# A change to a kernel

A Trainium2 kernel in raw Bass for eight cores. Each change is traced through the code before it is run; then its result is given, and at the end why.

## The inputs

From the reference program:

~~~python
kernel_name = 'mk_macaron_d2_jaxref_r8_1ef8f4'
~~~

The reference program's inputs, by name, type and shape, before any split over the cores:

~~~text
L0_attn_x: float32 [16, 512, 128]
L0_attn_in_proj_w: float32 [384, 128]
L0_attn_in_proj_b: float32 [384]
L0_attn_out_proj_w: float32 [128, 128]
L0_attn_out_proj_b: float32 [128]
L0_ffn_Wq: float32 [128, 128]
L0_ffn_Wk: float32 [128, 128]
L0_ffn_Wv: float32 [128, 128]
L0_ffn_Wo: float32 [128, 128]
L0_ffn_Wff: float32 [128, 128]
L1_attn_ln1_w: float32 [128]
L1_attn_ln1_b: float32 [128]
L1_attn_wq: float32 [128, 128]
L1_attn_bq: float32 [128]
L1_attn_wk: float32 [128, 128]
L1_attn_bk: float32 [128]
L1_attn_wv: float32 [128, 128]
L1_attn_bv: float32 [128]
L1_attn_wo: float32 [128, 128]
L1_attn_bo: float32 [128]
L1_attn_ln2_w: float32 [128]
L1_attn_ln2_b: float32 [128]
L1_attn_fc_w: float32 [128, 512]
L1_attn_fc_b: float32 [512]
L1_attn_proj_w: float32 [512, 128]
L1_attn_proj_b: float32 [128]
L1_ffn_w_gate: float32 [352, 128]
L1_ffn_w_up: float32 [352, 128]
L1_ffn_w_down: float32 [128, 352]
~~~

## The kernel

This version passes the check below. Parts that the changes do not touch are left out, as marked.

~~~python
from contextlib import ExitStack
import numpy as np
import concourse.bass as bass
from concourse import mybir
from concourse.alu_op_type import AluOpType as ALU
ACT = mybir.ActivationFunctionType
AX = mybir.AxisListType
F32 = mybir.dt.float32
BF16 = mybir.dt.bfloat16
U32 = mybir.dt.uint32
CORES = 8
P = 128
BATCHES, SEQ, D = 16, 512, 128
NB = BATCHES // CORES
NT = SEQ // P
H, DH = 16, 8
HG = 4
NG = H // HG
# ... lines 19 to 99 left out
    f_max:3.51-58 f_invert:3.6 f_max:3.59-63 f_invert:3.7 f_x:2.0 q_stats:0 wo:3 q_apply:0 scales_x:0.0-2 ff:3
    round_x:0.0-3 f_x:3.0
"""
STAGE1_PE = """
    f_xT:0 f_q:0 f_k:0 f_v:0 a_weights:0 w4:0.0-2 f_xT:1 f_q:1 f_k:1 f_v:1 f_scores:0.0-14 f_av:0.0-1 f_scores:0.15-21
    f_av:0.2-3 f_scores:0.22-30 f_av:0.4-5 f_scores:0.31-38 f_av:0.6-7 f_scores:0.39-45 f_av:0.8-9 f_scores:0.46-54
    f_av:0.10-11 f_scores:0.55-62 f_av:0.12-13 f_scores:0.63 f_scores:1.0-5 f_av:0.14-15 f_scores:1.6-11 wo:0
    f_scores:1.12-15 f_av:1.0-1 zT:0 f_scores:1.16-19 ff:0 f_scores:1.20-21 f_av:1.2 f_scores:1.22-23 f_av:1.3
    f_scores:1.24-30 a_xT:0 f_av:1.4 f_scores:1.31 a_q:0 a_k:0 f_scores:1.32 f_av:1.5 f_scores:1.33-36 f_av:1.6
    f_scores:1.37-40 f_av:1.7 f_scores:1.41-45 f_av:1.8 f_scores:1.46-48 f_av:1.9 f_scores:1.49-56 f_av:1.10
    f_scores:1.57-58 f_av:1.11 f_scores:1.59-61 a_max:0.0-9 f_scores:1.62-63 a_max:0.10 f_av:1.12 a_max:0.11-14
    f_av:1.13 a_max:0.15-17 mT:0.0 f_av:1.14-15 a_max:0.18-20 wo:1 a_max:0.21 a_scores:0.0-3 zT:1 ff:1 a_scores:0.4-6
    mT:0.1 a_max:0.22 a_scores:0.7-9 a_max:0.23-28 a_v:0 a_scores:0.10-13 a_av:0.0 a_scores:0.14-15 a_av:0.1
    a_scores:0.16-18 a_av:0.2 a_scores:0.19 a_max:0.29-30 a_av:0.3 a_xT:1 a_max:0.31-33 a_q:1 a_max:0.34-35 mT:0.2
    a_k:1 a_max:0.36 a_av:0.4 a_max:0.37-41 a_av:0.5 a_scores:0.20-23 a_av:0.6 a_scores:0.24 a_av:0.7 a_max:0.42-43
    a_scores:0.25-27 a_av:0.8 a_scores:0.28-29 mT:0.3 uT:0.0-1 a_v:1 a_av:0.9-11 a_scores:0.30-31 uT:0.2
    a_scores:0.32-39 a_av:0.12 a_max:1.0-7 a_av:0.13 a_max:1.8-12 a_av:0.14 a_max:1.13-14 a_av:0.15 a_max:1.15-17
    mT:1.0 a_max:1.18-21 uT:0.3 a_max:1.22-24 cT:0 a_max:1.25 mT:1.1 a_max:1.26-28 a_wo:0 a_scores:1.0-8 a_max:1.29-30
    a_av:1.0 a_scores:1.9 a_max:1.31-33 f_xT:2 a_max:1.34 a_scores:1.10-11 f_q:2 f_k:2 mT:1.2 a_scores:1.12-15
    a_av:1.1 a_scores:1.16 a_max:1.35 a_scores:1.17-18 a_max:1.36-37 a_av:1.2 a_max:1.38-40 a_av:1.3 a_max:1.41-43
    uT:1.0 a_scores:1.19-21 a_av:1.4 a_scores:1.22-25 mT:1.3 a_scores:1.26-28 a_av:1.5 a_scores:1.29 a_av:1.6-7 f_v:2
    uT:1.1 a_scores:1.30-37 a_av:1.8 a_scores:1.38-39 a_av:1.9-10 f_scores:2.0-4 a_av:1.11 f_scores:2.5-6 a_av:1.12
    uT:1.2 f_scores:2.7 a_av:1.13 f_scores:2.8-9 a_av:1.14 f_scores:2.10 a_av:1.15 f_scores:2.11-14 f_av:2.0 uT:1.3
    f_av:2.1 cT:1 f_scores:2.15-19 a_wo:1 f_scores:2.20-21 f_av:2.2-3 f_scores:2.22-29 f_av:2.4-5 f_scores:2.30-37
    f_av:2.6 f_xT:3 f_av:2.7 f_scores:2.38 f_q:3 f_k:3 f_scores:2.39 f_v:3 f_scores:2.40-45 f_av:2.8-9
    f_scores:2.46-54 f_av:2.10 f_scores:2.55-56 f_av:2.11 f_scores:2.57-62 f_av:2.12 f_scores:2.63 f_av:2.13
    f_scores:3.0-6 f_av:2.14 f_scores:3.7-8 f_av:2.15 f_scores:3.9-12 wo:2 f_scores:3.13-14 f_av:3.0 zT:2
    f_scores:3.15-17 f_av:3.1 ff:2 f_scores:3.18-20 f_av:3.2-3 f_scores:3.21-30 f_av:3.4-5 f_scores:3.31-38 f_av:3.6
    f_scores:3.39 f_av:3.7 f_scores:3.40-46 f_av:3.8-9 f_scores:3.47-54 f_av:3.10 f_scores:3.55-57 f_av:3.11
# ... lines 129 to 134 stand in the diff
STAGE2_POOL = """
    q_scale:1 divide_x:1 divide_h:0.0 scale_x:1 divide_h:0.1-2 scale_h:0.0 divide_h:0.3 scale_h:0.1-2 divide_h:1.0
    scale_h:0.3 scale_h:1.0 divide_h:1.1-2 l_scale:0.0 scale_h:1.1 divide_h:1.3 scale_h:1.2-3 l_scale:0.1 l_scale:1.0
    features:0.0-1 l_scale:1.1 features:0.2 features:0.3 dprod:0 mult1:0.2 qn:0 features:1.0-1 features:1.2
    features:1.3 dprod:1 mult1:1.2 qn:1 l_scale:0.2 x_plus:0 l_scale:1.2 q_scale:2 divide_x:2 x_plus:1 scale_x:2
    q_scale:3 divide_x:3 divide_h:2.0-1 scale_x:3 scale_h:2.0 divide_h:2.2-3 scale_h:2.1-2 divide_h:3.0 scale_h:2.3
    divide_h:3.1-2 scale_h:3.0-1 divide_h:3.3 scale_h:3.2-3
"""
STAGE2_ACT = """
    silu:0.0-2 magic:0.0 silu:0.3 magic:0.1 q_xT:1 magic:0.2 hT:0.0 silu:1.0 hT:0.1 magic:0.3 silu:1.1 hT:0.2 silu:1.2
    magic:1.0 hT:0.3 silu:1.3 magic:1.1-2 hT:1.0 magic:1.3 hT:1.1-3 z:0 zT:0 project:0.0-3 z:1 zT:1 project:1.0-3
    attT:0 z2:0 z2T:0 gelu:0.0-1 attT:1 gelu:0.2-3 z2:1 z2T:1 gelu:1.0-3 q_xT:2 silu:2.0-2 magic:2.0 silu:2.3
    magic:2.1 q_xT:3 magic:2.2 silu:3.0 hT:2.0-1 magic:2.3 silu:3.1-2 magic:3.0 silu:3.3 hT:2.2 magic:3.1 hT:2.3
    magic:3.2 hT:3.0-1 magic:3.3 hT:3.2-3
"""
STAGE2_DVE = """
    q_stats:1 q_apply:1 scales_x:1.0 scales_x:1.1 scales_x:1.2 h:0.0 h_max:0.0 h_over:0.0 h_inv:0.0 round_x:1.0
    round_x:1.1 round_x:1.2 round_x:1.3 h:0.1 h_max:0.1 h_over:0.1 h_inv:0.1 bias:0 operands:0 h_exponent:0.0 h:0.2
    h_max:0.2 h_shift:0.0 h_over:0.2 h_round:0.0 h_inv:0.2 h_exponent:0.1 h:0.3 h_max:0.3 h_shift:0.1 h_over:0.3
    h_round:0.1 h_inv:0.3 h_exponent:0.2 h_shift:0.2 h_round:0.2 h:1.0 h_max:1.0 h_over:1.0 h_inv:1.0 h_exponent:0.3
    h_shift:0.3 h_round:0.3 h:1.1 h_max:1.1 h_over:1.1 h_inv:1.1 h_exponent:1.0 h:1.2 h_max:1.2 h_shift:1.0 h_over:1.2
    h_round:1.0 h_inv:1.2 q_x:0 l_stats:0 h_exponent:1.1 h:1.3 h_max:1.3 h_shift:1.1 h_over:1.3 h_round:1.1 h_inv:1.3
    l_apply:0 h_exponent:1.2 h_shift:1.2 h_round:1.2 h_exponent:1.3 h_shift:1.3 h_round:1.3 z_stats:0 shift:0.1 q_x:1
    l_stats:1 l_apply:1 z_stats:1 shift:1.1 mult1:0.1 ksum:0 mult1:0.0 sum1:0.1 sum1:0.0 mult1:0.3 den:0.0 den:0.1
    den:0.2 sum1:0.3 sum1:0.2 mult2:0.1 mult2:0.0 mult2:0.3 mult2:0.2 mult1:1.1 ksum:1 mult1:1.0 sum1:1.1 sum1:1.0
    x1:0 x1_stats:0 mult1:1.3 den:1.0 den:1.1 den:1.2 sum1:1.3 sum1:1.2 mult2:1.1 mult2:1.0 mult2:1.3 mult2:1.2
    shift:0.2 x1:1 x1_stats:1 shift:1.2 l_x:0 q_stats:2 q_apply:2 scales_x:2.0 scales_x:2.1 scales_x:2.2 round_x:2.0
    round_x:2.1 round_x:2.2 round_x:2.3 l_x:1 q_stats:3 h:2.0 h_max:2.0 h_over:2.0 h_inv:2.0 q_apply:3 scales_x:3.0
    scales_x:3.1 scales_x:3.2 h:2.1 h_max:2.1 h_over:2.1 h_inv:2.1 round_x:3.0 round_x:3.1 round_x:3.2 round_x:3.3
# ... lines 164 to 191 left out
def macaron(nc,
# ... lines 193 to 197 left out
    with ExitStack() as ctx:
        x = ctx.enter_context(nc.sbuf_tensor("x", [P, NB * NT * D], F32))
# ... lines 200 to 204 left out
        x_loaded = [ctx.enter_context(nc.semaphore(f"x_loaded{i}")) for i in range(NB)]
        ident_done, consts = (ctx.enter_context(nc.semaphore(name)) for name in ("ident_done", "consts"))
        with nc.Block() as block:
            @block.sync
            def _(sp):
                for i in range(NB):
# ... lines 211 to 241 left out
def attention_layers(nc, env, qx, ffn_weights, attn_weights, fp4_weights, wT, wdT, x_loaded):
# ... lines 243 to 245 left out
    with ExitStack() as ctx:
        def sb(name, shape, dt=F32):
            return ctx.enter_context(nc.sbuf_tensor(name, shape, dt))
# ... lines 249 to 254 left out
        def bank(step, n, i=0):
            return ps_ring[:, banks[step, n, i], :]
        qs, ks = ([sb(f"{name}{i}", [P, H, SEQ], BF16) for i in range(NB)] for name in ("qs", "ks"))
# ... lines 258 to 261 left out
        scr_q = nc.dram_tensor("scratch_q", (NB, PARTS, P, SEQ), BF16, kind="Internal").ap()
        scr_k = nc.dram_tensor("scratch_k", (NB, DH, PARTS, H, SEQ), BF16, kind="Internal").ap()
# ... lines 264 to 277 left out
        f_v = [sb(f"f_v{i}", [P, NT, H, DH]) for i in range(2)]
# ... lines 279 to 301 left out
        a_va = [sb(f"a_va{i}", [P, NT, H * EW + VW - EW]) for i in range(NB)]
# ... lines 303 to 322 left out
        stacked = [[sem(f"stacked{i}_{c}") for c in range(len(STACK_HEADS))] for i in range(NB)]
        w4 = fp4_weight_buffers(ctx, nc, used, [a_pt[name][i][:, :, :].rearrange("p j t -> p (j t)")[:, 0:COLS]
                                                for name, i in (("A", 0), ("A", 1), ("B", 0))])
        def xcols(n, tile=0, tiles=1):
            first = (n % NB) * NT * D + tile * D
            return slice(first, first + tiles * D)
        def stack_use(layer, n):
            return 2 if layer == "a" else 1 + 2 * (n // NB)
# ... lines 331 to 334 left out
        def _(sp):
# ... lines 336 to 349 left out
            def rows_of_minus_one():
                sp.wait_ge(minus_done, 1)
                sp.wait_ge(padded, 2 * NB)
                for t in ks:
                    sp.dma_start(t[MROW:P, :, :], minus[:, :].unsqueeze(1).broadcast_to([PARTS, H, SEQ])).then_inc(minus_rows, 16)
            def spill(layer, n, p):
                b = n % NB
# ... lines 357 to 361 left out
            def stack(layer, n, p, c):
                b = n % NB
                if c == 0:
                    for w in "qk":
                        sp.wait_ge(spilled[w], SPILLED[w] * (p + 1))
                    if layer == "f" and n < NB:
# ... lines 368 to 370 left out
                    elif n >= NB:
# ... lines 372 to 379 left out
                sp.dma_start(qs[b][0:SROWS, heads, :].rearrange("p h t -> p (h t)"),
                             q_src.unsqueeze(1).broadcast_to([PARTS * DH, PARTS, width])).then_inc(stacked[b][c], 16)
# ... lines 382 to 400 left out
        def _(pool):
            pool.memset(minus[:, :].bitcast(U32), MINUS_ONES).then_inc(minus_done, 1)
            w4_zero(pool, w4)
            def later_constants():
# ... lines 405 to 410 left out
                for va in a_va:
                    pool.memset(va[:, :, :], 1.0).then_inc(va_ones, 1)
# ... lines 413 to 430 left out
            def scale_values(n, q):
# ... lines 432 to 438 left out
                pool.tensor_tensor(f_vs[q][:, :, :, g * DH:(g + 1) * DH],
                                   f_v[n % 2][:, 2 * half:2 * half + 2, g * HG:(g + 1) * HG, :],
                                   f_inv[:, b, :, :, :].broadcast_to([P, 2, HG, DH]), ALU.mult).then_inc(f_vs_done, 1)
# ... lines 442 to 498 left out
        def _(act):
            act.wait_ge(consts, CONSTS)
            act.activation(warm[:, :], neg_half[:, :], ACT.Exp)
            def f_exps(n, r):
# ... lines 503 to 506 left out
                act.activation(pt[q % NBUF][:, j, i * SEQ:(i + 1) * SEQ], bank("f_scores", n, r), ACT.Exp,
                               bias=f_negmax[:, r % 16:r % 16 + 1],
                               accum_out=f_sums[:, q % NBUF, i, j:j + 1]).then_inc(f_exp_done, 1)
            def f_first_part(n, w):
# ... lines 511 to 514 left out
                act.activation(parts[w][:, 0, :], bank(f"f_{w}", n), ACT.Copy,
                               scale=FFN_SCALE if w == "q" else 1.0).then_inc(part1[w], 1)
            def turned_x(p):
# ... lines 518 to 520 left out
                src = bank("f_xT", F_PASS.index(p)) if p in F_PASS else bank("a_xT", A_PASS.index(p))
                act.activation(xnT[:, :], src, ACT.Copy).then_inc(xT_done, 1)
            def q_turned_x():
                act.wait_ge(qx["T_pe"], 1)
                act.activation(qx["T0"][:, :], bank("q_xT", 0), ACT.Copy).then_inc(qx["T_done"], 1)
            def f_values(n):
# ... lines 527 to 529 left out
                act.activation(f_v[n % 2][:, :, :, :].rearrange("p t h d -> p (t h d)"), bank("f_v", n),
# ... lines 531 to 536 left out
            def f_turned_z(n):
# ... lines 538 to 540 left out
                act.activation(f_zT[:, :], bank("zT", n), ACT.Copy).then_inc(f_zT_done, 1)
# ... lines 542 to 549 left out
            def a_first_part(n, w):
# ... lines 551 to 554 left out
                act.activation(parts[w][:, 0, :], bank(f"a_{w}", n), ACT.Identity,
                               bias=(a_bq if w == "q" else a_bk)[:, 0:1]).then_inc(part1[w], 1)
            def a_exps(n, sl):
# ... lines 558 to 565 left out
                act.activation(buffers[gi % len(buffers)][:, first:first + heads, :].rearrange("p j t -> p (j t)"),
                               bank("a_scores", n, sl), ACT.Exp, scale=ATT_SCALE).then_inc(a_exp_done, 1)
            def a_turned_max(n, g):
# ... lines 569 to 572 left out
                act.activation(a_mrows[g % 2][:, :], bank("mT", n, g).bitcast(BF16)[0:PARTS * HG, 0:SEQ],
# ... lines 574 to 580 left out
            def a_turned_context(n):
# ... lines 582 to 584 left out
                act.activation(a_cxT[:, :], bank("cT", n), ACT.Copy).then_inc(a_cT_done, 1)
# ... lines 586 to 617 left out
        def _(dve):
# ... lines 619 to 628 left out
            def f_stats(n):
                if n < NB:
                    dve.wait_ge(x_loaded[n], 16)
                else:
                    dve.wait_ge(a_x_updated, n - NB + 1)
# ... lines 634 to 656 left out
            def f_first_rest(n, w):
# ... lines 658 to 661 left out
                dve.scalar_tensor_tensor(out=rest[w][:, :], in0=bank(f"f_{w}", n), scalar=FFN_SCALE if w == "q" else 1.0,
                                         in1=parts[w][:, 0, :], op0=ALU.mult, op1=ALU.subtract).then_inc(rest_done[w], 1)
                second_part(p, w)
            def f_maxima(n, r):
                dve.wait_ge(f_sc_pe, 64 * n + r + 1)
                dve.tensor_reduce(f_negmax[:, r % 16:r % 16 + 1], bank("f_scores", n, r), AX.X, ALU.max,
# ... lines 668 to 681 left out
            def f_z_of(n):
# ... lines 683 to 685 left out
                dve.tensor_copy(f_z[:, :, :], bank("wo", n).rearrange("p (t d) -> p t d", d=D)).then_inc(f_z_done[0], 1)
                dve.wait_ge(f_z_done[0], n + 1)
                f_squares(n, 0, f_z)
            def f_z2_of(n):
# ... lines 690 to 693 left out
                for t in range(NT):
                    last = dve.tensor_scalar(f_z2[:, t, :], bank("ff", n)[:, t * D:(t + 1) * D], f_rn[:, 0, t:t + 1], None, ALU.mult)
# ... lines 696 to 698 left out
            def q_stats():
                dve.wait_ge(f_x_updated, NB + 1)
                x_stats(dve, qx, 0)
            def q_normalise():
                dve.wait_ge(f_sc_pe, 64 * (NB + 1))
# ... lines 704 to 709 left out
            def a_weights():
                dve.wait_ge(a_turned_pe, 1)
                for i, dst in ((0, a_wq), (1, a_wk)):
                    dve.tensor_copy(dst[:, :].rearrange("p (d h) -> p d h", d=DH),
                                    bank("a_weights", 0)[:, i * P:(i + 1) * P].rearrange("p (h d) -> p d h", d=DH)).then_inc(a_wt_done, 1)
                dve.tensor_copy(a_wv[:, :], bank("a_weights", 0)[:, 2 * P:3 * P]).then_inc(a_wt_done, 1)
                dve.tensor_copy(a_wo[:, :], bank("a_weights", 0)[:, 3 * P:4 * P]).then_inc(a_wt_done, 1)
            def a_first_rest(n, w):
# ... lines 718 to 720 left out
                dve.scalar_tensor_tensor(out=rest[w][:, :], in0=bank(f"a_{w}", n), scalar=(a_bq if w == "q" else a_bk)[:, 0:1],
                                         in1=parts[w][:, 0, :], op0=ALU.add, op1=ALU.subtract).then_inc(rest_done[w], 1)
                second_part(p, w)
            def a_values(n):
                dve.wait_ge(proj_pe["v"], A_PASS[n] + 1)
                dve.wait_ge(va_ones, NB)
                for t in range(NT):
                    last = dve.tensor_tensor(a_va[n][:, t, 0:H * EW].rearrange("p (h e) -> p h e", e=EW)[:, :, 0:DH],
                                             bank("a_v", n)[:, t * D:(t + 1) * D].rearrange("p (h d) -> p h d", d=DH),
                                             a_bv[:, :].rearrange("p (h d) -> p h d", d=DH), ALU.add)
                last.then_inc(a_v_done, 1)
            def a_maxima(n, sl):
# ... lines 733 to 737 left out
                dve.tensor_reduce(a_mx[:, g % 2, t, first:first + heads],
                                  bank("a_max", n, sl)[:, 0:heads * width].rearrange("p (h w) -> p h w", w=width), AX.X,
                                  ALU.max).then_inc(a_max_done, 1)
            def a_normalise(n, g):
# ... lines 742 to 745 left out
                src = bank("uT", n, g).rearrange("p (t h c) -> p t h c", t=NT, c=VW)
# ... lines 747 to 750 left out
                dve.tensor_tensor(a_cx[:, :, g * HG * DH:(g + 1) * HG * DH].rearrange("p t (h d) -> p t h d", d=DH),
                                  src[:, :, :, 0:DH], a_rden[:, :, :, :].broadcast_to([P, NT, HG, DH]),
                                  ALU.mult).then_inc(a_cx_done, 1)
            def a_update_x(n):
                dve.wait_ge(a_wo_pe, n + 1)
                for t in range(NT):
                    last = dve.tensor_tensor(a_biased[:, t, :], bank("a_wo", n)[:, t * D:(t + 1) * D], a_bo[:, :], ALU.add)
# ... lines 758 to 761 left out
            for step, n, i in steps(STAGE1_DVE):
# ... lines 763 to 780 left out
                if step == "w4_copy":
                    w4_copy(dve, w4, [bank("w4", 0, i) for i in range(3)], wT, wdT)
# ... lines 783 to 811 left out
        def _(pe):
# ... lines 813 to 828 left out
            def f_scores(n, r):
                i, j, q = r % 2, (r // 2) % 4, r // 8
                g, kb = q // 2, 2 * (q % 2) + i
                b = n % NB
# ... lines 833 to 850 left out
            def a_maxima(n, sl):
# ... lines 852 to 861 left out
                last = pe.matmul(dst[:, 0:heads * width].rearrange("p (h w) -> p h w", w=width)[:, :, t * P:width],
                                 identb[:, :], mask_qk[:, :].unsqueeze(1).broadcast_to([P, heads, P]),
                                 start=False, stop=True)
                last.then_inc(a_max_pe, 1)
            def a_scores(n, sl):
                g, (name, first, heads) = sl // EXPS, EXP_SLOTS[sl % EXPS]
                if n == 0 and sl == 0:
                    pe.wait_ge(minus_rows, 16 * NB)
# ... lines 870 to 1012 left out
def fp4_weight_buffers(ctx, nc, used, space):
    def sb(name, shape):
        return ctx.enter_context(nc.sbuf_tensor(f"w4_{name}", shape, F32))
# ... lines 1016 to 1032 left out
def w4_quantise(dve, w4):
# ... lines 1034 to 1037 left out
    def over(t):
        return t[:, :, :].broadcast_to([P, COLS // QB, QB])
# ... lines 1040 to 1061 left out
def w4_turn(pe, w4, bank, ident, m):
    y, turned = w4["y"], w4["turned"]
    pe.wait_ge(w4["chain"], W4_STEPS)
    for c in range(CH):
        rows = P if c < CH - 1 else LAST
        if m < 2:
            last = pe.transpose(bank[:, c * P:c * P + rows],
                                y[0:rows, (m * CH + c) * D:(m * CH + c + 1) * D], ident[0:rows, 0:rows])
        else:
            last = pe.transpose(bank[0:rows, c * D:(c + 1) * D], y[:, DOWN + c * P:DOWN + c * P + rows], ident[:, :])
# ... lines 1072 to 1079 left out
def batch_cols(n, t=0, tiles=1):
    first = (n % NB) * NT * D + t * D
    return slice(first, first + tiles * D)
def fp4_input(ctx, nc, x, neg_half):
    qx = {"x": x, "neg_half": neg_half}
    for name, shape in (("bnst", [P, NT, 6]), ("mv", [P, NT, 2]), ("vare", [P, NT]), ("rstd", [P, NT]),
                        ("amax", [P, XB, 1]), ("scale", [P, XB, 1]), ("over", [P, XB, 1]), ("inv", [P, XB, 1]),
                        ("T0", [P, SEQ])):
        qx[name] = ctx.enter_context(nc.sbuf_tensor(f"xq_{name}", shape, F32))
# ... lines 1089 to 1094 left out
def x_over(small):
    return small[:, :, :].broadcast_to([P, XB, QB])
# ... lines 1097 to 1161 left out
def fp4_and_linear_layers(nc, env, qx, wT, wdT, out, stored, l_weights):
# ... lines 1163 to 1165 left out
    with ExitStack() as ctx:
        def sb(name, shape, dt=F32):
            return ctx.enter_context(nc.sbuf_tensor(f"s2_{name}", shape, dt))
# ... lines 1169 to 1173 left out
        ps_gate, ps_up, ps_hT, ps_down = ps("gate"), ps("up"), ps("hT"), ps("down")
        ps_turn, ps_out = ps("turn_bank"), ps("out_bank")
        ps_pair = [ps(f"pair{i}") for i in range(2)]
        gate_banks, up_banks = (ps_gate, ps_pair[0]), (ps_up, ps_pair[1])
        minus_magic = sb("minus_magic", [P, 1])
        for name in ("xn", "y", "m", "q"):
            qx[name] = sb(f"x_{name}", [P, NT * D])
        qx["T1"] = sb("x_T1", [P, SEQ])
        silu = [sb(f"silu{i}", [P, FF]) for i in range(2)]
        h, hy, hm, hq = ([sb(f"{name}{i}", [P, FF]) for i in range(NT)] for name in ("h", "hy", "hm", "hq"))
        h_amax, h_scale, h_over, h_inv = (
            [sb(f"{name}{i}", [P, HB, 1]) for i in range(NT)] for name in ("h_amax", "h_scale", "h_over", "h_inv"))
        hqT = [sb(f"hqT{i}", [P, CH * P]) for i in range(2)]
        minus_magic_done = sem("minus_magic_done")
        h_amax_done, h_scale_done, h_over_done, h_inv_done = (
            sem(name) for name in ("h_amax_done", "h_scale_done", "h_over_done", "h_inv_done"))
        h_divided, h_exponent, h_magic, h_shifted, h_rounded, h_quantised = (
            sem(name) for name in ("h_divided", "h_exponent", "h_magic", "h_shifted", "h_rounded", "h_quantised"))
        gateup_pe, silu_done, h_done = sem("gateup_pe"), sem("silu_done"), sem("h_done")
        hT_pe, hT_done, down_pe, q_x_updated = sem("hT_pe"), sem("hT_done"), sem("down_pe"), sem("q_x_updated")
        wraw, wqkv = sb("wraw", [P, 3, D]), sb("wqkv", [P, 3, D])
        wo, wfc, wproj = sb("wo", [P, D]), sb("wfc", [P, MLP]), sb("wproj", [P, MCH, D])
        ln_col, fcb = sb("ln_col", [P, 4]), sb("fcb", [P, MCH])
        brow, brest = sb("brow", [BIASES, D]), sb("brest", [BIASES, D])
        bparts = sb("bparts", [BIASES, PARTS, D], BF16)
        bias, ones = sb("bias", [PARTS, BIASES * D], BF16), sb("ones", [PARTS, P], BF16)
        l_bnst = [sb(f"l_bnst{i}", [P, NT, 6]) for i in range(3)]
        l_mv = [sb(f"l_mv{i}", [P, NT, 2]) for i in range(3)]
        l_vare, l_rstd, l_shift = ([sb(f"l_{name}{i}", [P, NT]) for i in range(3)] for name in ("vare", "rstd", "shift"))
        normed = sb("normed", [P, NB * NT * D])
        z, z2 = sb("z", [P, NT * D]), sb("z2", [P, NT * D])
# ... lines 1205 to 1213 stand in the diff
        x1 = [sb(f"x1_{i}", [P, NT * D]) for i in range(NB)]
        gT, x_plus = sb("gT", [P, MCH, SEQ]), sb("x_plus", [P, NT * D])
        loaded, cols_loaded, permuted, ones_done, split_done, bias_done = (
            sem(name) for name in ("loaded", "cols_loaded", "permuted", "ones_done", "split_done", "bias_done"))
        l_stats_done, l_bn_done, l_vare_done, l_rstd_done, l_shift_done, applied = (
            [sem(f"l_{name}{i}") for i in range(3)]
            for name in ("stats_done", "bn_done", "vare_done", "rstd_done", "shift_done", "applied"))
        zT_pe, zT_done, qkv_pe, below_done, er_done, v_done, f_done = (
            sem(name) for name in ("zT_pe", "zT_done", "qkv_pe", "below_done", "er_done", "v_done", "f_done"))
        mult1_done, kv_done, mult2_done, attT_pe = (
            [sem(f"{name}{i}") for i in range(NT)] for name in ("mult1_done", "kv_done", "mult2_done", "attT_pe"))
        ksum_done, dprod_done, den_done, dene_done, rden_done, qn_done, attT_done, wo_pe, x1_done = (
            sem(name) for name in ("ksum_done", "dprod_done", "den_done", "dene_done", "rden_done", "qn_done",
                                   "attT_done", "wo_pe", "x1_done"))
        z2T_pe, z2T_done, fc_pe, gelu_done, proj_pe, x_plus_done, l_x_updated = (
            sem(name) for name in ("z2T_pe", "z2T_done", "fc_pe", "gelu_done", "proj_pe", "x_plus_done", "l_x_updated"))
        cols = batch_cols
        def over(small, count):
# ... lines 1232 to 1237 stand in the diff
            if n >= 1:
                eng.wait_ge(attT_pe[t], n)
            keys = f[n][:, t, 1, 0, :].rearrange("p (d h) -> p d h", d=DH)
# ... lines 1241 to 1247 stand in the diff
            eng.wait_ge(qn_done, n + 1)
# ... lines 1249 to 1255 stand in the diff
        def _(sp):
            for i, w in enumerate((wq_in, wk_in, wv_in)):
                sp.dma_start(wraw[:, i, :], w).then_inc(loaded, 16)
            with nc.allow_non_contiguous_dma(reason="a bias by dim, then head"):
                for i, b in enumerate((bq_in, bk_in, bv_in, bo_in, proj_b)):
                    if i in (1, 2):
                        sp.dma_start(brow[i:i + 1, :].rearrange("o (d h) -> o d h", d=DH),
                                     b.rearrange("(o h d) -> o d h", o=1, d=DH)).then_inc(loaded, 16)
                    else:
                        sp.dma_start(brow[i:i + 1, :], b.rearrange("(o d) -> o d", o=1)).then_inc(loaded, 16)
            with nc.allow_non_contiguous_dma(reason="one value per partition"):
                for i, w in enumerate((ln1_w, ln1_b, ln2_w, ln2_b)):
                    sp.dma_start(ln_col[:, i:i + 1], w.rearrange("(d o) -> d o", o=1)).then_inc(cols_loaded, 16)
                sp.dma_start(fcb[:, :], fc_b.rearrange("(c p) -> p c", p=P)).then_inc(cols_loaded, 16)
            sp.dma_start(wo[:, :], wo_in).then_inc(cols_loaded, 16)
            sp.dma_start(wfc[:, :], fc_w).then_inc(cols_loaded, 16)
            sp.dma_start(wproj[:, :, :], proj_w.rearrange("(c p) d -> p c d", p=P)).then_inc(cols_loaded, 16)
            sp.wait_ge(split_done, 5)
            for i in range(BIASES):
                sp.dma_start(bias[:, i * D:(i + 1) * D], bparts[i:i + 1, :, :]).then_inc(bias_done, 16)
            for i in range(NB):
                sp.wait_ge(q_x_updated, NB + i + 1)
                sp.dma_start(out[i].rearrange("(t p) d -> p t d", p=P),
                             x[:, cols(i, 0, NT)].rearrange("p (t d) -> p t d", d=D)).then_inc(stored, 16)
            sp.wait_ge(stored, 16 * NB)
        @block.gpsimd
        def _(pool):
            pool.memset(minus_magic[:, :], -MAGIC).then_inc(minus_magic_done, 1)
# ... lines 1284 to 1311 left out
            def denominator_products(n):
                pool.wait_ge(ksum_done, n + 1)
                shape = [P, NT, H, DH]
                pool.tensor_tensor(dprod[n][:, :, :].rearrange("p (t h) d -> p t h d", t=NT),
                                   f[n][:, :, 0, 0, :].rearrange("p t (h d) -> p t h d", d=DH),
                                   ksum[n][:, :, :].unsqueeze(2).broadcast_to(shape), ALU.mult).then_inc(dprod_done, 1)
            def normalise_queries(n):
                pool.wait_ge(rden_done, n + 1)
                pool.tensor_tensor(qn[n][:, :, :].rearrange("p (t h) d -> p t h d", t=NT),
                                   f[n][:, :, 0, 0, :].rearrange("p t (h d) -> p t h d", d=DH),
                                   rden[n][:, :].rearrange("p (t h) -> p t h", t=NT).unsqueeze(3).broadcast_to(
                                       [P, NT, H, DH]), ALU.mult).then_inc(qn_done, 1)
# ... lines 1324 to 1355 left out
        def _(act):
# ... lines 1357 to 1362 left out
            def q_silu(n, t):
                j = NT * n + t
                act.wait_ge(gateup_pe, j + 1)
                if j >= 2:
                    act.wait_ge(h_done, j - 1)
# ... lines 1368 to 1375 left out
                if j >= 2:
                    act.wait_ge(down_pe, j - 1)
                act.activation(hqT[t % 2][:, 0:(CH - 1) * P], ps_hT[:, 0:(CH - 1) * P], ACT.Copy)
                act.activation(hqT[t % 2][0:LAST, (CH - 1) * P:CH * P],
                               ps_hT[0:LAST, (CH - 1) * P:CH * P], ACT.Copy).then_inc(hT_done, 1)
            def normalise(n, i, src, dst, turned):
                act.wait_ge(l_shift_done[i], n + 1)
                if n >= 1:
                    act.wait_ge(turned, n)
                for t in range(NT):
                    act.activation(dst[:, t * D:(t + 1) * D], src(t), ACT.Identity, bias=l_shift[i][:, t:t + 1],
                                   scale=l_rstd[i][:, t:t + 1]).then_inc(applied[i], 1)
            def l_normalise(n):
                normalise(n, 1, lambda t: normed[:, cols(n, t)], z, zT_pe)
            def l_normalise2(n):
                normalise(n, 2, lambda t: x1[n][:, t * D:(t + 1) * D], z2, z2T_pe)
            def l_turned_z(n):
                act.wait_ge(zT_pe, n + 1)
                if n == 0:
                    act.wait_ge(cols_loaded, 16 * COL_LOADS)
                if n >= 1:
                    act.wait_ge(qkv_pe, NT * n)
                act.activation(xnT[:, :], ps_turn[:, :], ACT.Identity, bias=ln_col[:, 1:2],
                               scale=ln_col[:, 0:1]).then_inc(zT_done, 1)
            def l_project(n, t):
                act.wait_ge(qkv_pe, NT * n + t + 1)
                if n >= 1:
                    act.wait_ge(f_done, NT * (n - 1) + t + 1)
# ... lines 1404 to 1410 stand in the diff
            def l_turned_att(n):
                for t in range(NT):
                    act.wait_ge(attT_pe[t], n + 1)
                if n >= 1:
                    act.wait_ge(wo_pe, n)
                act.activation(attT[:, :], ps_hT[:, :], ACT.Copy).then_inc(attT_done, 1)
            def l_turned_z2(n):
                act.wait_ge(z2T_pe, n + 1)
                if n >= 1:
                    act.wait_ge(fc_pe, MCH * n)
                act.activation(z2T[:, :], ps_turn[:, :], ACT.Identity, bias=ln_col[:, 3:4],
                               scale=ln_col[:, 2:3]).then_inc(z2T_done, 1)
            def l_gelu(n, c):
                act.wait_ge(fc_pe, MCH * n + c + 1)
                if n >= 1 and c == 0:
                    act.wait_ge(proj_pe, n)
                act.activation(gT[:, c, :], ps_pair[c % 2][:, :], ACT.Gelu, bias=fcb[:, c:c + 1]).then_inc(gelu_done, 1)
            for step, n, t in steps(STAGE2_ACT):
                if step == "q_xT":
                    q_turned_x(n)
                if step == "magic":
                    q_magic(n, t)
                if step == "silu":
                    q_silu(n, t)
                if step == "hT":
                    q_turned_h(n, t)
                if step == "z":
                    l_normalise(n)
                if step == "zT":
# ... lines 1440 to 1451 left out
        def _(dve):
# ... lines 1453 to 1465 left out
            def q_stats(n):
                if n >= NB:
                    dve.wait_ge(l_x_updated, n - NB + 1)
# ... lines 1469 to 1475 left out
            def h_multiply(n, t):
# ... lines 1477 to 1480 left out
                dve.tensor_tensor(h[t][:, :], silu[t % 2][:, :], up_banks[t % 2][:, 0:FF], ALU.mult).then_inc(h_done, 1)
            def h_max(n, t):
                j = NT * n + t
                dve.wait_ge(h_done, j + 1)
# ... lines 1485 to 1507 left out
            def q_update_x(n):
                dve.wait_ge(down_pe, NT * (n + 1))
                xc = x[:, cols(n, 0, NT)]
                dve.scalar_tensor_tensor(out=xc, in0=ps_down[:, :], scalar=0.5, in1=xc,
                                         op0=ALU.mult, op1=ALU.add).then_inc(q_x_updated, 1)
            def l_operands():
                dve.wait_ge(loaded, 16 * ROW_LOADS)
                dve.tensor_copy(wqkv[:, 0, :], wraw[:, 0, :]).then_inc(permuted, 1)
                for i in (1, 2):
                    dve.tensor_copy(wqkv[:, i, :].rearrange("p (d h) -> p d h", d=DH),
                                    wraw[:, i, :].rearrange("p (h d) -> p d h", d=DH)).then_inc(permuted, 1)
            def bias_parts():
                dve.wait_ge(loaded, 16 * ROW_LOADS)
                dve.tensor_copy(bparts[:, 0, :], brow[:, :]).then_inc(split_done, 1)
                dve.wait_ge(split_done, 1)
                dve.tensor_tensor(brest[:, :], brow[:, :], bparts[:, 0, :], ALU.subtract).then_inc(split_done, 1)
                dve.wait_ge(split_done, 2)
                dve.tensor_copy(bparts[:, 1, :], brest[:, :]).then_inc(split_done, 1)
                dve.wait_ge(split_done, 3)
                dve.tensor_tensor(brest[:, :], brest[:, :], bparts[:, 1, :], ALU.subtract).then_inc(split_done, 1)
                dve.wait_ge(split_done, 4)
                dve.tensor_copy(bparts[:, 2, :], brest[:, :]).then_inc(split_done, 1)
            def l_apply(n):
                dve.wait_ge(l_rstd_done[0], n + 1)
                for t in range(NT):
                    dve.tensor_scalar(normed[:, cols(n, t)], x[:, cols(n, t)], l_mv[0][:, t, 0:1], l_rstd[0][:, t:t + 1],
                                      ALU.subtract, ALU.mult).then_inc(applied[0], 1)
            def l_shift_of(n, i):
                dve.wait_ge(l_rstd_done[i], n + 1)
                dve.scalar_tensor_tensor(out=l_shift[i][:, :], in0=l_mv[i][:, :, 0], scalar=-1.0, in1=l_rstd[i][:, :],
                                         op0=ALU.mult, op1=ALU.mult).then_inc(l_shift_done[i], 1)
            def sum1(n, t):
# ... lines 1540 to 1546 stand in the diff
                dve.tensor_reduce(ksum[n][:, :, :], f[n][:, :, 1, 0, :].rearrange("p t (d h) -> p t d h", d=DH),
                                  AX.X, ALU.add).then_inc(ksum_done, 1)
            def denominators(n, i):
                if i == 0:
                    dve.wait_ge(dprod_done, n + 1)
                    dve.tensor_reduce(den[n][:, :], dprod[n][:, :, :], AX.X, ALU.add).then_inc(den_done, 1)
                if i == 1:
                    dve.wait_ge(den_done, n + 1)
                    dve.tensor_scalar(dene[n][:, :], den[n][:, :], EPS_DEN, None, ALU.add).then_inc(dene_done, 1)
                if i == 2:
                    dve.wait_ge(dene_done, n + 1)
                    dve.reciprocal(rden[n][:, :], dene[n][:, :]).then_inc(rden_done, 1)
            def l_add_attention(n):
                dve.wait_ge(wo_pe, n + 1)
                dve.tensor_tensor(x1[n][:, :], ps_out[:, :], normed[:, cols(n, 0, NT)], ALU.add).then_inc(x1_done, 1)
            def stats_of_x1(n):
                dve.wait_ge(x1_done, n + 1)
                l_stats(n, 2, lambda t: x1[n][:, t * D:(t + 1) * D])
            def l_update_x(n):
                dve.wait_ge(proj_pe, n + 1)
                dve.wait_ge(x_plus_done, n + 1)
                dve.tensor_tensor(x[:, cols(n, 0, NT)], ps_down[:, :], x_plus[:, :], ALU.add).then_inc(l_x_updated, 1)
            for step, n, t in steps(STAGE2_DVE):
                if step == "operands":
                    l_operands()
                if step == "bias":
                    bias_parts()
                if step == "q_stats":
                    q_stats(n)
# ... lines 1576 to 1610 left out
                    multiply2(dve, n, t)
                if step == "ksum":
                    key_sums(n)
                if step == "den":
                    denominators(n, t)
                if step == "x1":
                    l_add_attention(n)
                if step == "x1_stats":
                    stats_of_x1(n)
                if step == "l_x":
                    l_update_x(n)
        @block.tensor
        def _(pe):
            pe.wait_ge(ident_done, 1)
            free = {}
            def take(bank, semaphore, value):
                if bank in free:
                    pe.wait_ge(*free[bank])
                free[bank] = (semaphore, value)
            def turn(src, done):
                for t in range(NT):
                    last = pe.transpose(ps_turn[:, t * P:(t + 1) * P], src[:, t * D:(t + 1) * D], ident[:, :])
                last.then_inc(done, 1)
            def q_turn_x(n):
                take("turn", qx["T_done"], n + 1)
                pe.wait_ge(qx["quantised"], n + 1)
                turn(qx["q"], qx["T_pe"])
            def q_gate_up(n, t):
# ... lines 1639 to 1644 stand in the diff
                                     wT[:, m * FF:(m + 1) * FF], start=True, stop=True)
                last.then_inc(gateup_pe, 1)
            def q_turn_h(n, t):
                j = NT * n + t
                take("hT", hT_done, j + 1)
                pe.wait_ge(h_quantised, j + 1)
                for c in range(CH):
                    rows = P if c < CH - 1 else LAST
                    last = pe.transpose(ps_hT[0:rows, c * P:(c + 1) * P], hq[t][:, c * P:c * P + rows], ident[:, :])
                last.then_inc(hT_pe, 1)
            def q_down(n, t):
                if t == 0:
                    take("down", q_x_updated, n + 1)
                pe.wait_ge(hT_done, NT * n + t + 1)
                for c in range(CH):
                    rows = P if c < CH - 1 else LAST
                    last = pe.matmul(ps_down[:, t * D:(t + 1) * D], hqT[t % 2][0:rows, c * P:(c + 1) * P],
                                     wdT[0:rows, c * D:(c + 1) * D], start=(c == 0), stop=(c == CH - 1))
                last.then_inc(down_pe, 1)
            def l_turn_z(n):
                take("turn", zT_done, n + 1)
                pe.wait_ge(applied[1], NT * (n + 1))
                turn(z, zT_pe)
# ... lines 1668 to 1673 stand in the diff
                pe.wait_ge(zT_done, n + 1)
                bank = ps_pair[t % 2]
                pe.matmul(bank[:, 0:3 * D], xnT[:, t * P:(t + 1) * P],
                          wqkv[:, :, :].rearrange("p i d -> p (i d)"), start=True, stop=False)
                pe.matmul(bank[:, 0:3 * D], ones[:, :], bias[:, 0:3 * D], start=False, stop=True).then_inc(qkv_pe, 1)
            def l_sum_and_turn(n, t):
                if t == 1:
                    take("hT", attT_done, n + 1)
                pe.wait_ge(mult2_done[t], n + 1)
                for c in range(DH):
                    last = pe.matmul(ps_hT[:, t * P:(t + 1) * P], prod[t][:, c * D:(c + 1) * D], ident[:, :],
                                     start=(c == 0), stop=(c == DH - 1))
                last.then_inc(attT_pe[t], 1)
            def l_out(n):
                take("out", x1_done, n + 1)
                if n == 0:
                    pe.wait_ge(cols_loaded, 16 * COL_LOADS)
                pe.wait_ge(attT_done, n + 1)
                for t in range(NT):
                    pe.matmul(ps_out[:, t * D:(t + 1) * D], attT[:, t * P:(t + 1) * P], wo[:, :], start=True, stop=False)
                    last = pe.matmul(ps_out[:, t * D:(t + 1) * D], ones[:, :], bias[:, 3 * D:4 * D],
                                     start=False, stop=True)
                last.then_inc(wo_pe, 1)
            def l_turn_z2(n):
                take("turn", z2T_done, n + 1)
                pe.wait_ge(applied[2], NT * (n + 1))
                turn(z2, z2T_pe)
            def l_fc(n, c):
                take(c % 2, gelu_done, MCH * n + c + 1)
                pe.wait_ge(z2T_done, n + 1)
                pe.matmul(ps_pair[c % 2][:, :], wfc[:, c * P:(c + 1) * P], z2T[:, :],
                          start=True, stop=True).then_inc(fc_pe, 1)
# ... lines 1706 to 1711 stand in the diff
                              bias[:, 4 * D:5 * D].unsqueeze(1).broadcast_to([PARTS, NT, D]), start=True, stop=False)
                for t in range(NT):
                    last = pe.matmul(ps_down[:, t * D:(t + 1) * D], gT[:, c, t * P:(t + 1) * P], wproj[:, c, :],
                                     start=False, stop=(c == MCH - 1 and t == NT - 1))
                if c == MCH - 1:
                    last.then_inc(proj_pe, 1)
            for step, n, t in steps(STAGE2_PE):
                if step == "q_xT":
                    q_turn_x(n)
                if step == "gateup":
                    q_gate_up(n, t)
                if step == "hT":
                    q_turn_h(n, t)
                if step == "down":
                    q_down(n, t)
                if step == "zT":
                    l_turn_z(n)
                if step == "qkv":
                    l_qkv(n, t)
                if step == "attT":
                    l_sum_and_turn(n, t)
                if step == "wo":
                    l_out(n)
                if step == "z2T":
                    l_turn_z2(n)
                if step == "fc":
                    l_fc(n, t)
                if step == "proj":
# ... lines 1740 to 1747 left out
def kernel(**inputs):
# ... lines 1749 to 1752 left out
    for name in _INS:
        a = np.ascontiguousarray(inputs[name])
        shape = (NB, SEQ, D) if name == "L0_attn_x" else a.shape
        shared[f"in_{name}"] = a
        args.append(nc.dram_tensor(f"in_{name}", shape, mybir.dt.from_np(a.dtype), kind="ExternalInput").ap())
    args.append(nc.dram_tensor("out", (NB, SEQ, D), F32, kind="ExternalOutput").ap())
    macaron(nc, *args)
    x = shared["in_L0_attn_x"]
    per_core = [{**shared, "in_L0_attn_x": np.ascontiguousarray(x[c * NB:(c + 1) * NB])} for c in range(CORES)]
    results = run_bass_kernel_spmd(nc, per_core, core_ids=list(range(CORES))).results
    return np.concatenate([r["out"] for r in results], axis=0)
~~~

## The check

Each version is built for the chip and then run in the instruction-level simulator with its race detector on. The run must end, and the outputs must be finite and agree with the reference within bounds. A version can fail by a data race, a semaphore race, a deadlock, NaN or inf, wrong values, a read of memory that it has not written, or a refusal by the build. The simulator fills memory that was never written with NaN and refuses most reads of bytes that still belong to an earlier tile. The race detector takes semaphore waits and drains, with what follows from them, as order. Queue order serves between TensorE's matmuls and transposes, except in the row-tile case below; on another engine it does not order a compute instruction's write after an earlier compute instruction's read, whatever the distance. It also counts as data races, when nothing orders them, two engines on one PSUM bank and 32-partition quadrant, reads included; two matmuls from different row tiles of one tiling mode into one bank and quadrant; and two Pool instructions in which different Q7 cores both read or both write the same 16 partitions, the cores being counted from each operand's start partition. A wait on an engine's compute instruction covers its earlier compute instructions. Most reads of SBUF or PSUM bytes last written under another tensor's name are refused, padding included.

## Change 1, to the kernel above

~~~diff
--- before.py
+++ after.py
@@ -129,6 +129,7 @@
     f_scores:3.58-62 f_av:3.12 f_scores:3.63 f_av:3.13-15 wo:3 zT:3 ff:3 q_xT:0
 """
 GATE_UP_BANKS = (("gate", "up"), (0, 1))
+POOL_TILE = 2
 XB, HB, MCH = NT * D // QB, FF // QB, MLP // P
 ROW_LOADS, COL_LOADS = 8, 8
 BIASES = 5
@@ -1205,9 +1206,9 @@
         xnT, z2T, attT = sb("xnT", [P, SEQ]), sb("z2T", [P, SEQ]), sb("attT", [P, SEQ])
         below, e, r = sb("below", [P, 2, 2 * D]), sb("e", [P, NT, 2 * D]), sb("r", [P, NT, 2 * D])
         f = [sb(f"f{i}", [P, NT, 2, 1, D]) for i in range(NB)]
-        va = [sb(f"va{i}", [P, NT, DH, H]) for i in range(NB)]
+        va_homes = [sb("va_pool", [P, NB, D]), ps_gate, ps_down]
         prod = [sb(f"prod{i}", [P, DH * D]) for i in range(NT)]
-        kv = [sb(f"kv{i}", [P, DH, DH]) for i in range(NT)]
+        kv = [ps_up[:, t * DH * DH:(t + 1) * DH * DH].rearrange("p (e d) -> p e d", d=DH) for t in range(NT)]
         ksum, dprod, qn = ([sb(f"{name}{i}", shape) for i in range(NB)] for name, shape in (
             ("ksum", [P, NT, DH]), ("dprod", [P, NT * H, DH]), ("qn", [P, NT * H, DH])))
         den, dene, rden = ([sb(f"{name}{i}", [P, NT * H]) for i in range(NB)] for name in ("den", "dene", "rden"))
@@ -1232,6 +1233,9 @@
             return small.broadcast_to([P, count, QB])
         def blocks(t):
             return t[:, :].rearrange("p (b q) -> p b q", q=QB)
+        def va(n, t):
+            home = va_homes[0][:, n, :] if t == POOL_TILE else va_homes[1 + n][:, t * D:(t + 1) * D]
+            return home.rearrange("p (e h) -> p e h", h=H)
         def multiply1(eng, n, t):
             eng.wait_ge(f_done, NT * n + t + 1)
             eng.wait_ge(v_done, NT * n + t + 1)
@@ -1241,7 +1245,7 @@
             shape = [P, DH, DH, H]
             eng.tensor_tensor(prod[t][:, :].rearrange("p (e d h) -> p e d h", e=DH, d=DH),
                               keys.unsqueeze(1).broadcast_to(shape),
-                              va[n][:, t, :, :].unsqueeze(2).broadcast_to(shape),
+                              va(n, t).unsqueeze(2).broadcast_to(shape),
                               ALU.mult).then_inc(mult1_done[t], 1)
         def multiply2(eng, n, t):
             eng.wait_ge(kv_done[t], n + 1)
@@ -1249,7 +1253,7 @@
             shape = [P, DH, H, DH]
             eng.tensor_tensor(prod[t][:, :].rearrange("p (d h e) -> p d h e", d=DH, h=H),
                               qn[n][:, t * H:(t + 1) * H, :].rearrange("p h d -> p d h").unsqueeze(3).broadcast_to(shape),
-                              kv[t][:, :, :].rearrange("p e d -> p d e").unsqueeze(2).broadcast_to(shape),
+                              kv[t].rearrange("p e d -> p d e").unsqueeze(2).broadcast_to(shape),
                               ALU.mult).then_inc(mult2_done[t], 1)
         block = ctx.enter_context(nc.Block())
         @block.sync
@@ -1404,7 +1408,7 @@
                 bank = ps_pair[t % 2]
                 act.activation(below[:, t % 2, :], bank[:, 0:2 * D], ACT.Relu, scale=-1.0).then_inc(below_done, 1)
                 act.activation(r[:, t, :], bank[:, 0:2 * D], ACT.Relu)
-                act.activation(va[n][:, t, :, :], bank[:, 2 * D:3 * D].rearrange("p (e h) -> p e h", h=H),
+                act.activation(va(n, t), bank[:, 2 * D:3 * D].rearrange("p (e h) -> p e h", h=H),
                                ACT.Copy).then_inc(v_done, 1)
                 act.wait_ge(below_done, NT * n + t + 1)
                 act.activation(e[:, t, :], below[:, t % 2, :], ACT.Exp, scale=-1.0).then_inc(er_done, 1)
@@ -1540,7 +1544,7 @@
                 dve.wait_ge(mult1_done[t], n + 1)
                 if n >= 1:
                     dve.wait_ge(mult2_done[t], n)
-                dve.tensor_reduce(kv[t][:, :, :], prod[t][:, :].rearrange("p (e d h) -> p e d h", e=DH, d=DH),
+                dve.tensor_reduce(kv[t], prod[t][:, :].rearrange("p (e d h) -> p e d h", e=DH, d=DH),
                                   AX.X, ALU.add).then_inc(kv_done[t], 1)
             def key_sums(n):
                 dve.wait_ge(f_done, NT * (n + 1))
@@ -1639,6 +1643,9 @@
                 j = NT * n + t
                 for name in GATE_UP_BANKS[t % 2]:
                     take(name, h_done, j + 1)
+                if n == NB and t == 0:
+                    for tile in range(NT):
+                        pe.wait_ge(mult2_done[tile], NB)
                 pe.wait_ge(qx["T_done"], n + 1)
                 for bank, m in ((gate_banks[t % 2], 0), (up_banks[t % 2], 1)):
                     last = pe.matmul(bank[:, 0:FF], qx[f"T{n % 2}"][:, t * P:(t + 1) * P],
@@ -1668,6 +1675,7 @@
             def l_qkv(n, t):
                 take(t % 2, v_done, NT * n + t + 1)
                 if n == 0 and t == 0:
+                    pe.wait_ge(h_done, NB * NT - 1)
                     pe.wait_ge(permuted, 3)
                     pe.wait_ge(bias_done, 16 * BIASES)
                     pe.wait_ge(ones_done, 1)
@@ -1706,6 +1714,9 @@
             def l_proj(n, c):
                 if c == 0:
                     take("down", l_x_updated, n + 1)
+                if c == 0 and n == 0:
+                    for tile in range(NT):
+                        pe.wait_ge(mult1_done[tile], NB)
                 pe.wait_ge(gelu_done, MCH * n + c + 1)
                 if c == 0:
                     pe.matmul(ps_down[:, :], ones[:, :],
~~~

### Trace

1. Hunks in order.
 - `POOL_TILE = 2` is added.
 - `va` moves from SBUF to `va_homes`: an SBUF tensor for tile 2, `ps_gate` for batch 0 and `ps_down` for batch 1.
 - `kv` moves to 64-column slices of `ps_up`.
 - The helper `va(n, t)` is added.
 - `multiply1`, `multiply2`, `l_project` and `sum1` use the new operands.
 - `q_gate_up` at n=2, t=0 waits for `mult2_done[0..3]` at 2.
 - `l_qkv(0,0)` waits for `h_done` at 7.
 - `l_proj(0,0)` waits for `mult1_done[0..3]` at 2.

2. Shapes and bounds. `va(n,t)` takes 128 fp32 columns, t=3 giving 384:512, the end of a 2 KiB bank. It is reshaped to (8, 16), matching `bank[:, 2*D:3*D]` as (e h). `kv[3]` covers columns 192:256. In `va_pool`, `[:, n, :]` with n=0..1 is in bounds. Everything fits.

3. Engine legality. Pool appears in the tables only with `mult1:0.2` and `mult1:1.2`, both tile 2, whose va is in SBUF. All `mult2` and `sum1` entries are on DVE, so Pool never touches PSUM. `multiply1` on DVE has one PSUM input (va) with f in SBUF. `multiply2` has qn in SBUF and kv in PSUM. The Trainium skill's PSUM page allows one PSUM tensor input per Vector instruction and 4-byte writes from ScalarE and VectorE, and these are fp32. Legal.

4. Does `ps_gate` or `ps_up` still hold stage data when va(0,·) is written? The last batch-1 use is j=6 (t=2); t=3 uses the pair banks. `l_qkv(0,0)` waits `h_done` >= 7, which is j=6 finished on DVE, and that covers the matmul and the silu behind it. ACT writes va after `qkv_pe` >= 1, so this follows. `kv` is written by DVE, which runs `h:1.2` earlier, and `sum1` waits `mult1_done[t]`, reached through `v_done` and thus through `h_done` 7. Ordered.

5. Can the `h_done` 7 wait deadlock? `l_qkv(0,0)` already waits for `zT_done` 1. On ACT, `zT:0` follows `silu:1.3`, which waits `gateup_pe` 8. So PE must have issued every batch-1 gate/up before qkv, and DVE's `h:1.2` needs nothing from qkv. No cycle.

6. `ps_down` for va(1,·). The previous reader is `q_x:1` on DVE. ACT's `z:1` waits `l_shift_done[1]` >= 2, and DVE's `shift:1.1` stands after `q_x:1`. ACT runs `z:1` before `project:1.0`, so the bank is released. The next writer, `l_proj(0,0)`, waits for all four `mult1_done` at 2. Those cover the ACT writes too, since each mult1 waits on `v_done`. Could that wait block? ACT's `gelu:0.0` comes after `z2:0`, which needs `shift:0.2`, and that is after all of DVE's batch-1 mult2 entries. The mult1 counts are therefore already reached.

7. `q_gate_up(2,0)` overwrites `ps_gate` and `ps_up`. `mult2_done[t]` >= 2 means the last kv reads are over, and each follows its own mult1 through `kv_done`. Batch-0 va reads came earlier. The mult2 instructions do not depend on batch-2 gate/up. Closed.

8. kv reuse across batches. `sum1(1,t)` waits `mult2_done[t]` >= 1 before overwriting kv[t]. `ps_up` is touched only by DVE in this phase. No second engine is there.

9. Now ACT against DVE inside one va bank. Batch 0 puts tiles 0, 1 and 3 into `ps_gate`, on all 128 partitions. ACT writes them in order 0, 1, 3 with `v_done` 1, 2, 4. DVE reads them under `eng.wait_ge(v_done, NT * n + t + 1)`. The skill's PSUM page says two engines on one bank and quadrant collide whatever the columns. Does anything separate `project:0.3` from the first DVE read?

10. The DVE table runs `z_stats:1 shift:1.1 mult1:0.1 ksum:0 mult1:0.0`. For `mult1:0.1` the direct waits are `f_done` >= 2 and `v_done` >= 2. Tile 3's va write is `v_done` 4, so these waits do not include it.

11. Indirect order through `shift:1.1`: it waits `l_rstd_done[1]` >= 2. Pool's order is `features:0.0-1 l_scale:1.1 features:0.2 features:0.3`. Reaching `l_scale:1.1` therefore needs only the first two features, hence the exponentials and relus of tiles 0 and 1. The body of features is left out. Its counterpart `act.wait_ge(f_done, NT * (n - 1) + t + 1)` is counted per tile, and `er_done` rises once per tile. Nothing printed has features 0.1 require tile 3.

12. The other direction: could ACT's `project:0.3` be held until `mult1:0.1` ends? Its wait is `qkv_pe` >= 4, and PE's `qkv:0.3` takes its pair bank on `v_done` >= 2. The PE table for this stage is left out, but a PE step that depends on `mult1:0.1` does so through `attT:0.1`. That needs `mult2_done[1]`, then `qn:0`, then `dprod:0`, which stands behind `features:0.3` on Pool and needs tile 3's projection. So tile 3 cannot wait for it without a cycle. The consumers of `mult1_done[1]` are `sum1` and the late `l_proj`.

13. Result for that pair: ACT's Copy into `ps_gate[:, 384:512]` and DVE's read of `ps_gate[:, 128:256]` have no order. In SBUF these were disjoint bytes; in PSUM they share a bank. From `ksum:0` on, DVE has waited `f_done` >= 4, so `mult1:0.0` and `mult1:0.3` are safe.

14. Batch 1 has the same form in `ps_down`. `mult1:1.1` needs `v_done` >= 6 and `f_done` >= 6 and stands before `ksum:1`. The write of va(1,3) is `v_done` 8, and `project:1.3` waits only `qkv_pe` 8 and `f_done` 4. A second unordered pair stands there.

15. Weighing. Ownership between phases, operand legality and progress all close. The fault left is the bank-level conflict between ACT writing tile 3's values and DVE multiplying tile 1, first in `ps_gate`, then in `ps_down`. The detector works from semaphore order, so the pair should be reported as a PSUM bank conflict. The remaining doubt is a stronger wait inside the unseen features body.

Verdict before the run: it fails with a data race (chance of passing: 8 in 100).

### Result

The version failed with a data race.

~~~text
PsumBankConflict: PSUM bank conflict (core 0): DVE READ(s2_gate) and the earlier Activation WRITE(s2_gate) both use PSUM bank 0, partitions 0-31, and nothing orders them: the earlier instruction is Activation instruction #455 and engine DVE is only synchronized with Activation instructions through #448.
Prior Instruction I-4925 : ACT Activation out=[dt.float32@s2_gate_set+384:[[512, 128], [1, 128]]] in=[dt.float32@s2_pair1_set+256:[[512, 128], [1, 128]], 0, 1, 0] func=ActivationFunctionType.Copy  update:S[s2_v_done]++1
Current Instruction I-5326 : DVE TensorTensor wait:S[s2_v_done]>=2 out=[dt.float32@s2_prod1_set:[[1024, 128], [1, 1024]]] in=[dt.float32@s2_f0_set+384:[[1024, 128], [0, 8], [1, 128]], dt.float32@s2_gate_set+128:[[512, 128], [16, 8], [0, 8], [1, 16]]] op=AluOpType.mult  update:S[s2_mult1_done1]++1
~~~

## Trying a fix

Steps 9 to 14 found this. Activation instruction #455 is the Copy of va(0, 3) into s2_gate+384; DVE's tile 1 multiply reads s2_gate+128 after v_done>=2, synchronized only through #448. This repair holds the PSUM reads for all four projections, in s2_down for batch 1 too.

~~~diff
--- before.py
+++ after.py
@@ -1239,5 +1239,5 @@
         def multiply1(eng, n, t):
             eng.wait_ge(f_done, NT * n + t + 1)
-            eng.wait_ge(v_done, NT * n + t + 1)
+            eng.wait_ge(v_done, NT * n + (t + 1 if t == POOL_TILE else NT))
             if n >= 1:
                 eng.wait_ge(attT_pe[t], n)
~~~

Each DVE multiply now follows the batch's last Copy, at v_done 4 or 8, so neither ps_gate nor ps_down has ACT writing beside a DVE read. The risk is deadlock, but project:0.3 precedes z:1 on ACT, and project:1.3 precedes attT:0 and needs f_done 4, none of which waits for the held multiply. The hidden PE order and a second bank conflict masked by this one remain as smaller doubts. Chance of passing: 88 in 100.

The patched version passed the check.

The pass confirms that holding DVE's multiplies for all four `v_done` counts of a batch orders both value banks, with no deadlock; the patched version was not run on a chip. It cures the fault and keeps the whole change. It gives up the overlap of tile 1's multiply with the later projections. The batch 1 wait was not tested apart from the batch 0 one, so its need is shown by the trace alone.

## Why change 1 failed

The rule that decides the case is in the Trainium skill's PSUM page: two engines on one bank and quadrant need an order even on disjoint columns. Before the change the same per-tile waits were enough, because `va` lay in SBUF, where ACT's write and DVE's read of disjoint bytes do not conflict.

By that page, accesses that coincide raise `PSUM_COLLISION` and mostly give the reader wrong data, so a chip can be harmed. Whether these two would coincide there was not run.

The trace in hindsight. Steps 9 to 13 decided it: the shared bank, the count that the read waits for, and the lack of an indirect order.

Step 11 rested on the left-out body of features, and step 12 partly on the left-out PE table. The result's report of how far DVE was synchronized settles the doubt in step 11. Step 13's safety of `mult1:0.0` also leans on the features body; the patched version no longer needs it, since that read now waits for `v_done` 4 itself.

Step 14's second pair in `ps_down` was never reported, because the check stopped at the first. The patched version orders it with the same line. It keeps `va` in `ps_gate` and `ps_down` and `kv` in `ps_up`, so its pass agrees with steps 4 to 8 in the simulator.

To carry over. When a buffer written tile by tile on one engine and read tile by tile on another moves from SBUF into one PSUM bank, its tiles on the same 32-partition quadrants, check that each read is ordered against the writes of the later tiles too, because a per-tile wait covers only that tile's write and the writes before it.
